# A change to a kernel

A Trainium2 kernel in raw Bass. Each change is traced through the code before it is run; then its result is given, and at the end why.

## The inputs

From the reference program:

~~~python
kernel_name = 'mk_vit_tower_d1_tok_img1024_r4_b50127'
~~~

The reference program's inputs, by name, type and shape:

~~~text
x: float32 [64, 3, 96, 96]
L0_tok_W: float32 [256, 768]
L0_tok_b: float32 [256]
L0_tok_class_token: float32 [1, 1, 256]
L0_tok_pos_embedding: float32 [1, 37, 256]
L0_attn_Wq: float32 [256, 256]
L0_attn_bq: float32 [256]
L0_attn_Wk: float32 [256, 256]
L0_attn_bk: float32 [256]
L0_attn_Wv: float32 [256, 256]
L0_attn_bv: float32 [256]
L0_attn_Wo: float32 [256, 256]
L0_attn_bo: float32 [256]
L0_attn_R: float32 [16, 16]
L0_ffn_rms_w: float32 [256]
L0_ffn_gate_w: float32 [8, 256]
L0_ffn_W1: float32 [8, 256, 1024]
L0_ffn_b1: float32 [8, 1024]
L0_ffn_W2: float32 [8, 1024, 256]
L0_ffn_b2: float32 [8, 256]
~~~

## The kernel

This version passes the check below. Parts that the changes do not touch are left out, as marked.

~~~python
from contextlib import ExitStack
import concourse.bass as bass
from concourse import mybir
F32 = mybir.dt.float32
F32R = mybir.dt.float32r
I32 = mybir.dt.int32
ALU = mybir.AluOpType
ACT = mybir.ActivationFunctionType
AX = mybir.AxisListType
P = 128
IMGS, N = 64, 37
T = IMGS * N
NT = -(-T // P)
D = 256
KD = D // P
PIX = 768
KP = PIX // P
HD = 16
GI = 8
NG = IMGS // GI
GC = GI * N
SL = 64
NE, FF = 8, 1024
KF = FF // P
NS = (T + NE * (P - 1)) // P
LN_EPS, RMS_EPS, Z_EPS = 1e-5, 1e-6, 1e-8
KB = 1024
def pipeline(eng, n, skew, body, first=None, by=2, start=0):
    lo = first or (skew + 1 + by) // by * by
    hi = n // by * by
    for i in range(start, lo):
        body(i, i % by)
    with eng.Fori(lo // by, hi // by) as j:
        for u in range(by):
            body(by * j + u, u)
    for i in range(hi, n + skew):
        body(i, i % by)
def inside(i, n):
    return not isinstance(i, int) or 0 <= i < n
def after(eng, sem, count):
    if not isinstance(count, int) or count > 0:
        eng.wait_ge(sem, count)
def settle(eng, sem, count, settled, value):
    if not isinstance(count, int):
        eng.wait_ge(settled, value)
    eng.wait_ge(sem, count)
def vit_kernel(nc, xin, w_all, Rm, tok_b, cls_tok, pos, small_d, bo, W1, b1, W2, b2, consts, ids, out):
    with ExitStack() as ctx:
        def at(name, shape, dt, offset):
            return nc.alloc_sbuf_tensor_at(name, shape, dt, offset=offset)
        def sem(name):
            return ctx.enter_context(nc.semaphore(name))
        arena_bytes = 212832
        base = -(-nc.sbuf_base // 32) * 32
        ctx.enter_context(nc.sbuf_tensor("arena", [P, arena_bytes // 4], F32))
        class Region:
            def __init__(self, start, end):
                self.at, self.end = start, end
            def put(self, name, shape, dt):
                size = 4
                for s in shape[1:]:
                    size *= s
                size = -(-size // 32) * 32
                t = at(name, shape, dt, base + self.at)
                self.at += size
                assert self.at <= self.end, (name, self.at, self.end)
                return t
        EB = 4 * (KD * FF + KF * D)
        wff = at("wff", [P, NE, KD * FF + KF * D], F32, base)
        WEMB = KP * D
        WQKV = 3 * KD * D
        top0 = NE * EB
# ... lines 73 to 82 left out
        s_sb = mid.put("s_sb", [P, KD, GC], F32)
        late1 = Region(6 * EB, top0)
        w_raw = late1.put("w_raw", [P, WEMB + WQKV + KD * D], F32)
        x_lo = [late1.put(f"x_lo{p}", [P, KP, P], F32R) for p in range(2)]
# ... lines 87 to 90 left out
        tab_tmp = late1.put("tab_tmp", [P, D], F32R)
        late2 = Region(6 * EB, top0)
        outT = late2.put("outT", [P, KD, NT * P], F32)
        kv_sb = late2.put("kv_sb", [P, 2, 2, 4 * P], F32)
        vt = [late2.put("vt0", [P, KD, GI, SL], F32), vt1]
        top = Region(top0, arena_bytes)
        cst = top.put("cst", [P, 5 * P + 2], F32)
        ident, mask = cst[:, 0:P], cst[:, P:2 * P]
        upper, ones = cst[:, 2 * P:3 * P], cst[:, 3 * P:4 * P]
        iota = cst[:, 4 * P:5 * P]
        valid = cst[:, 5 * P:5 * P + 1]
        id1 = top.put("id1", [P, NT], F32)
        small = top.put("small", [P, (3 + 1 + NE) * KD], F32)
        b_c = small[:, 0:3 * KD].rearrange("p (a k) -> p a k", k=KD)
        rms_c = small[:, 3 * KD:4 * KD]
        gate_sb = small[:, 4 * KD:].rearrange("p (k e) -> p k e", k=KD)
        b1_c = top.put("b1_c", [P, NE, KF], F32)
        eps_ln = top.put("eps_ln", [P, 1], F32)
        eps_n = top.put("eps_n", [P, 1], F32)
        eps_z = top.put("eps_z", [P, 1], F32)
        gate_rms = top.put("gate_rms", [P, KD, NE], F32)
        upper_r = top.put("upper_r", [P, P], F32R)
        unit = top.put("unit", [P, NE * NT], F32)
        mr = top.put("mr", [P, NT, 2], F32)
        std = top.put("std", [P, 2], F32)
        rstd = top.put("rstd", [P, 2], F32)
        mvt = [top.put(f"mvt{p}", [P, 2], F32) for p in range(2)]
        bn = [top.put(f"bn{p}", [P, 6], F32) for p in range(2)]
        gidx = top.put("gidx", [P, NS], I32)
        sidx = top.put("sidx", [P, NS], I32)
        slot_score = top.put("slot_score", [P, NS], F32)
        gi = [top.put(f"gi{p}", [P, 1], I32) for p in range(2)]
        si = [top.put(f"si{p}", [P, 1], I32) for p in range(2)]
        spare = top.put("spare", [P, 1], F32)
        e_tile = top.put("e_tile", [P, NS], I32)
        t19_0 = top.put("t19_0", [P, NT], F32)
        t19_1 = top.put("t19_1", [P, NT], F32)
        t19_2 = top.put("t19_2", [P, NT], F32)
        h_start = top.at
        h_tok = top.put("h_tok", [P, NT, D], F32)
        bias_start = top.at
        w1_s = [top.put(f"w1_s{p}", [P, KD, FF], F32) for p in range(2)]
        top.at += NE // 2 * FF * 4
        b2_bc = top.put("b2_bc", [P, NE, D], F32)
        work_start = top.at
        ph2 = Region(bias_start, work_start)
        wq_hi = ph2.put("wq_hi", [P, 3, KD, D], F32R)
        wq_lo = ph2.put("wq_lo", [P, 3, KD, D], F32R)
        blk = ph2.put("blk", [P, P], F32)
        r_hi = ph2.put("r_hi", [P, P], F32R)
        r_lo = ph2.put("r_lo", [P, P], F32R)
        q_hi = ph2.put("q_hi", [P, KD, GC], F32R)
        q_lo = ph2.put("q_lo", [P, KD, GC], F32R)
        k_hi = ph2.put("k_hi", [P, KD, GC], F32R)
        k_lo = ph2.put("k_lo", [P, KD, GC], F32R)
        kp = [ph2.put(f"kp{p}", [P, KD, GI, SL], F32) for p in range(2)]
        s_q = ph2.put("s_q", [P, KD, GC], F32)
        work = Region(work_start, arena_bytes)
        wo_hi = work.put("wo_hi", [P, KD, D], F32R)
        wo_lo = work.put("wo_lo", [P, KD, D], F32R)
        bo_split = work.put("bo_split", [P, D], F32R)
        ones_r = work.put("ones_r", [P, P], F32R)
        work2 = Region(work.at, arena_bytes)
        rbd_raw = ph2.put("rbd_raw", [P, P], F32)
        bo_raw = work2.put("bo_raw", [P, D], F32)
# ... lines 156 to 158 left out
        s_k = ph2.put("s_k", [P, KD, GC], F32)
        work3 = Region(work.at, arena_bytes)
        oh = [(ph2 if p < 2 else work3).put(f"oh{p}", [P, KD, P], F32R) for p in range(4)]
        ol = [(ph2 if p < 2 else work3).put(f"ol{p}", [P, KD, P], F32R) for p in range(4)]
        late3 = Region(6 * EB + 4 * KD * NT * P, top0)
        g_tok = [late3.put(f"g_tok{p}", [P, D], F32) for p in range(2)]
        gT = [late3.put(f"gT{p}", [P, KD, P], F32) for p in range(2)]
        R = NE * NT
        rw = Region(work_start, arena_bytes)
        sp_hot = rw.put("sp_hot", [P, NT, P], F32R)
        rr = Region(h_start, bias_start)
        first_max = rw.put("first_max", [P, NE, NT], F32)
        onehot = rw.put("onehot", [P, NE, NT], F32R)
# ... lines 172 to 174 left out
        mx = rw.put("mx", [P, NT], F32)
        t19 = [t19_0, t19_1, t19_2] + [rw.put(f"t19_{i}", [P, NT], F32) for i in range(3, 6)]
        slot_i = rw.put("slot_i", [P, NT], I32)
        st_i = rw.put("st_i", [P, NT], I32)
        sp_i = rw.put("sp_i", [P, NT], I32)
        t8 = [rw.put(f"t8_{i}", [P, NE], F32) for i in range(6)]
        t8i = rw.put("t8i", [P, NE], I32)
        t26 = [rw.put(f"t26_{i}", [P, NS], F32) for i in range(3)]
        cmp26 = rw.put("cmp26", [P, NS, NE], F32)
        st_hot = rr.put("st_hot", [P, NT, NS], F32)
        sc_hi = rw.put("sc_hi", [P, NT], F32R)
        payload = rr.put("payload", [P, NT, 3, NS], F32R)
        ffn_a, ffn_b = Region(h_start, bias_start), Region(work_start, arena_bytes)
        act_f = [ffn_a.put(f"act_f{p}", [P, KF, P], F32) for p in range(2)]
        h2c = [ffn_a.put(f"h2c{p}", [P, D], F32) for p in range(2)]
        y_sb = ffn_a.put("y_sb", [P, D], F32)
        row = [ffn_b.put(f"row{p}", [P, D + 2], F32) for p in range(2)]
        x_sb = [ffn_b.put(f"x_sb{p}", [P, D], F32) for p in range(2)]
        xT = [ffn_b.put(f"xT{p}", [P, KD, P], F32) for p in range(2)]
        o_sb = [ffn_b.put(f"o_sb{p}", [P, D], F32) for p in range(2)]
        bank = [ctx.enter_context(nc.psum_tensor(f"bank{i}", [P, 2, 512], F32)) for i in range(4)]
        def bk(i):
            return bank[i // 2][:, i % 2, :]
        rows_d = nc.dram_tensor("rows_scratch", [NT * P, D + 2], F32).ap()
        out_rows = out.rearrange("b n d -> (b n) d")
        s = {}
        for name in (
            "w_in0 w_in1 w_rest_in tab_in cst_in zeroed w_emb_hi w_emb_lo w_hi w_split tab_sum tab_hi tab_lo tab_done blk_done rbd_zero r_in "
            "x_in0 x_in1 x_in2 x_in3 x_hi_ready x_lo_ready emb_half emb_mm h_ready bn_done var_ready std_ready rstd_ready xhat_ready "
            "xhat_T xn_hi_ready xn_lo_ready tail_zero bo_hi bo_ready "
            "v_mm q_mm k_mm v_ready q_hi_ready q_lo_ready sq_ready k_hi_ready k_lo_ready sk_ready fq_mm fk_mm "
            "qp_ready kp_ready pair_T pair_ready kv_mm kv_ready z_ready s_mm o_mm s_copied out_ready "
            "oh_ready ol_ready wo_mm h2_bn h2_mv h2_std h2_rstd h2_kept mr_saved g_ready h2_saved gate_done gT_mm gT_ready logits_mm "
            "rt rt_act rt_pe st_hot_ready hot_ready hot_mm payload_ready payload_pool gather_table tables "
            "wff_in bias_in "
            "gi_ready si_ready row_in0 row_in1 x_ready row_copied x_T xT_ready w1_a w1_b s1_mm pre_act act_ready s2_mm y_ready o_ready "
            "o_saved0 o_saved1"
        ).split():
            s[name] = sem(name)
        S = type("S", (), s)
        x_in = [S.x_in0, S.x_in1, S.x_in2, S.x_in3]
        row_in, o_saved = [S.row_in0, S.row_in1], [S.o_saved0, S.o_saved1]
        block = ctx.enter_context(nc.Block())
        PIECES = {NT - 3: 2, NT - 2: 0, NT - 1: 1, NT: 3}
        def piece(wq, wo, c):
            return wq[:, c, :, :].rearrange("p k d -> p (k d)") if c < 3 else wo[:].rearrange("p k d -> p (k d)")
        CST = 16 * 6
        WO_BANK = (0, 1, 5, 6)
        HB = KP // 2
        @block.sync
        def _(sp):
            def load_x(i, p):
                after(sp, S.x_lo_ready, 2 * (i - 3))
                sp.dma_start(x_raw[p][:], xin[bass.ds(i, 1)].rearrange("a p k t -> (a p) k t")
                             if not isinstance(i, int) else xin[i]).then_inc(x_in[p], 16)
            wh = HB * D
            sp.dma_start(w_raw[:, 0:wh], w_all[:, 0:wh]).then_inc(S.w_in0, 16)
            load_x(0, 0)
            sp.dma_start(w_raw[:, wh:WEMB], w_all[:, wh:WEMB]).then_inc(S.w_in1, 16)
            for o in (0, 64):
                sp.dma_start(tab_raw[o:o + N, :], pos[0]).then_inc(S.tab_in, 16)
                sp.dma_start(tab_add[o:o + 1, :], cls_tok[0]).then_inc(S.tab_in, 16)
                sp.dma_start(tab_add[o + 1:o + N, :], tok_b[None, :].broadcast_to([N - 1, D])).then_inc(S.tab_in, 16)
            load_x(1, 1)
            load_x(2, 2)
            sp.dma_start(cst[:], consts).then_inc(S.cst_in, 16)
            load_x(3, 3)
            sp.dma_start(small[:], small_d).then_inc(S.cst_in, 16)
            sp.dma_start(id1[:], ids).then_inc(S.cst_in, 16)
            sp.dma_start(b1_c[:], b1).then_inc(S.cst_in, 16)
            for o in (0, 64):
                sp.dma_start(bo_raw[o:o + 1, :], bo[None, :]).then_inc(S.cst_in, 16)
            sp.dma_start(w_raw[:, WEMB:], w_all[:, WEMB:]).then_inc(S.w_rest_in, 16)
            sp.wait_ge(S.rbd_zero, 1)
            for h in range(P // HD):
                sp.dma_start(rbd_raw[h * HD:(h + 1) * HD, h * HD:(h + 1) * HD], Rm).then_inc(S.r_in, 16)
            with sp.Fori(1, NT // 4) as j:
                for p in range(4):
                    load_x(4 * j + p, p)
            for i in range(NT // 4 * 4, NT):
                load_x(i, i % 4)
            def load_expert(e, done):
                sp.dma_start(wff[:, e, 0:KD * FF].rearrange("p (k f) -> p k f", k=KD),
                             W1[e].rearrange("(k p) f -> p k f", p=P)).then_inc(done, 16)
                sp.dma_start(wff[:, e, KD * FF:].rearrange("p (k d) -> p k d", k=KF),
                             W2[e].rearrange("(k p) d -> p k d", p=P)).then_inc(done, 16)
            sp.wait_ge(S.xn_lo_ready, NT)
            load_expert(0, S.wff_in)
            load_expert(1, S.wff_in)
            load_expert(5, S.wff_in)
            sp.wait_ge(S.out_ready, NG)
            for e in range(2, 5):
                load_expert(e, S.wff_in)
            for c in range(5):
                i, n = 4 * c, min(4, NT - 4 * c)
                sp.wait_ge(S.h2_kept, i + n)
                sp.dma_start(rows_d[i * P:(i + n) * P, 0:D].rearrange("(i p) d -> p i d", p=P),
                             h_tok[:, i:i + n, :]).then_inc(S.h2_saved, 16)
            sp.wait_ge(S.g_ready, NT)
            sp.dma_start(rows_d[:, D:].rearrange("(i p) d -> p i d", p=P), mr[:]).then_inc(S.mr_saved, 16)
            sp.dma_start(b2_bc[:], b2[None].broadcast_to([P, NE, D])).then_inc(S.bias_in, 16)
            sp.wait_ge(S.logits_mm, NT)
            for e in range(6, NE):
                load_expert(e, S.wff_in)
        @block.gpsimd
        def _(pool):
            nc.gpsimd.memset(rbd_raw[:], 0.0).then_inc(S.rbd_zero, 1)
            for p in range(2):
                nc.gpsimd.memset(kp[p][:, :, :, N:], 0.0).then_inc(S.zeroed, 1)
            nc.gpsimd.memset(vt[1][:, :, :, N:], 0.0).then_inc(S.zeroed, 1)
            nc.gpsimd.memset(eps_ln[:], LN_EPS).then_inc(S.zeroed, 1)
            nc.gpsimd.memset(eps_n[:], RMS_EPS * LN_EPS)
            nc.gpsimd.memset(spare[:], 0.0)
            nc.gpsimd.memset(unit[:], 1.0)
            nc.gpsimd.memset(eps_z[:], Z_EPS).then_inc(S.zeroed, 1)
            def body(i, p):
                for h in range(2):
                    settle(pool, S.x_hi_ready, 2 * i + h + 1, S.cst_in, CST)
                    after(pool, S.emb_mm if h else S.emb_half, i - 1)
                    ks = slice(h * HB, h * HB + HB)
                    nc.gpsimd.tensor_tensor(x_lo[p % 2][:, ks, :], x_raw[p][:, ks, :], x_hi[p % 2][:, ks, :].bitcast(F32),
                                            ALU.subtract).then_inc(S.x_lo_ready, 1)
            pipeline(pool, NT, 0, body, by=4)
            pool.wait_ge(S.xn_lo_ready, NT)
            nc.gpsimd.memset(vt[0][:, :, :, N:], 0.0).then_inc(S.tail_zero, 1)
            nc.gpsimd.memset(outT[:, :, T:], 0.0).then_inc(S.tail_zero, 1)
            def low_out(i, p):
                settle(pool, S.oh_ready, i + 1, S.cst_in, CST)
                after(pool, S.wo_mm, i - 3)
                nc.gpsimd.tensor_tensor(ol[p][:], outT[:, :, bass.ds(i * P, P)], oh[p][:].bitcast(F32),
                                        ALU.subtract).then_inc(S.ol_ready, 1)
            pipeline(pool, NT, 0, low_out, by=4)
            pool.wait_ge(S.st_hot_ready, 1)
            for c, val in ((0, id1[:]), (2, t19_2[:])):
                nc.gpsimd.tensor_tensor(payload[:, :, c, :], st_hot[:], val[:, :, None].broadcast_to([P, NT, NS]),
                                        ALU.mult).then_inc(S.payload_pool, 1)
            pool.wait_ge(S.h2_saved, 16 * 5)
            pool.wait_ge(S.mr_saved, 16)
            def gather(t, p):
                pool.wait_ge(S.gather_table, 1)
                after(pool, S.x_ready, t - 1)
                after(pool, S.row_copied, t - 1)
                after(pool, row_in[p], 16 * (t // 2))
                nc.gpsimd.tensor_copy(gi[p][:], gidx[:, bass.ds(t, 1)]).then_inc(S.gi_ready, 1)
                pool.wait_ge(S.gi_ready, t + 1)
                nc.gpsimd.tensor_tensor(spare[:], spare[:], spare[:], ALU.add)
                nc.gpsimd.indirect_dma_start(
                    row[p][:], None, rows_d, bass.IndirectOffsetOnAxis(ap=gi[p][:, 0:1], axis=0)
                ).then_inc(row_in[p], 16)
            def scatter(t, p):
                if isinstance(t, int):
                    pool.wait_ge(S.tables, 1)
                settle(pool, S.o_ready, t + 1, S.tables, 1)
                after(pool, o_saved[p], 16 * (t // 2))
                nc.gpsimd.tensor_copy(si[p][:], sidx[:, bass.ds(t, 1)]).then_inc(S.si_ready, 1)
                pool.wait_ge(S.si_ready, t + 1)
                nc.gpsimd.tensor_tensor(spare[:], spare[:], spare[:], ALU.add)
                nc.gpsimd.indirect_dma_start(
                    out_rows, bass.IndirectOffsetOnAxis(ap=si[p][:, 0:1], axis=0), o_sb[p][:], None,
                    bounds_check=T - 1, oob_is_err=False).then_inc(o_saved[p], 16)
            def body4(t, p):
                if inside(t, NS):
                    gather(t, p)
                if inside(t - 3, NS):
                    scatter(t - 3, 1 - p)
            pipeline(pool, NS, 3, body4)
            pool.wait_ge(S.o_saved0, 16 * (NS // 2))
            pool.wait_ge(S.o_saved1, 16 * (NS // 2))
        @block.scalar
        def _(act):
            def w_half(h):
                act.wait_ge(S.w_in1 if h else S.w_in0, 16)
                nc.scalar.copy(wemb_hi[:, h * HB:(h + 1) * HB, :].rearrange("p k d -> p (k d)"),
                               w_raw[:, h * HB * D:(h + 1) * HB * D]).then_inc(S.w_emb_hi, 1)
            w_half(0)
            def body(i, p):
                if inside(i, NT):
                    act.wait_ge(x_in[p], 16 * (i // 4 + 1))
                    for h in range(2):
                        after(act, S.emb_mm if h else S.emb_half, i - 1)
                        ks = slice(HB, KP + 1) if h else slice(0, HB)
                        nc.scalar.copy(x_hi[p % 2][:, ks, :], x_raw[p][:, ks, :]).then_inc(S.x_hi_ready, 1)
                    if isinstance(i, int) and i == 0:
                        w_half(1)
# ... lines 359 to 366 left out
                if inside(j, NT):
                    act.wait_ge(S.xhat_T, j + 1)
                    nc.scalar.copy(xn_hi[:, :, bass.ds(j * P, P)],
                                   bk(3 - p % 2)[:, 0:D].rearrange("p (k t) -> p k t", k=KD)).then_inc(S.xn_hi_ready, 1)
                if isinstance(i, int) and i in PIECES:
                    act.wait_ge(S.w_rest_in, 16)
                    c = PIECES[i]
                    nc.scalar.copy(piece(wq_hi, wo_hi, c), w_raw[:, WEMB + c * KD * D:WEMB + (c + 1) * KD * D]).then_inc(S.w_hi, 1)
                    if c == 3:
                        act.wait_ge(S.r_in, 16 * (P // HD))
                        nc.scalar.mul(r_hi[:], rbd_raw[:], 0.25).then_inc(S.w_hi, 1)
            pipeline(act, NT, 3, body, 4, 4)
            def proj(g, mm, pair, hi, hi_ready, sq, sq_ready, bias_row, free):
                act.wait_ge(mm, g + 1)
                after(act, free, g)
                for m in range(KD):
                    ins = nc.scalar.activation(hi[:, m, :], bank[pair][:, m, 0:GC], ACT.Identity,
                                               bias=b_c[:, bias_row, m:m + 1])
                ins.then_inc(hi_ready, 1)
                for m in range(KD):
                    ins = nc.scalar.activation(sq[:, m, :], bank[pair][:, m, 0:GC], ACT.Square,
                                               bias=b_c[:, bias_row, m:m + 1])
                ins.then_inc(sq_ready, 1)
            def pairs(g, js):
                for j in js:
                    act.wait_ge(S.pair_T, 4 * g + j + 1)
                    after(act, S.kv_mm, 4 * g + j - 1)
                    nc.scalar.copy(kv_t[j % 2][:], bk(6 + j % 2)).then_inc(S.pair_ready, 1)
            def residual(i, p):
                q = p % 2
                if inside(i, NT):
                    after(act, S.wo_mm, i - 3)
                    nc.scalar.copy(oh[p][:], outT[:, :, bass.ds(i * P, P)]).then_inc(S.oh_ready, 1)
                j = i - 2
                if inside(j, NT):
# ... lines 402 to 408 left out
                if inside(j, NT):
                    act.wait_ge(S.gT_mm, j + 1)
                    nc.scalar.copy(gT[1 - q][:].rearrange("p k t -> p (k t)"), bk(3 - q)[:, 0:D]).then_inc(S.gT_ready, 1)
            def attend(i, p):
                g, h = i, i - 1
# ... lines 414 to 417 left out
                if inside(h, NG):
                    act.wait_ge(S.s_mm, h + 1)
                    after(act, S.out_ready, h)
                    nc.scalar.activation(s_sb[:], bank[2][:, :, 0:GC], ACT.Identity, bias=eps_z[:, 0:1],
                                         scale=-2.0 * HD).then_inc(S.s_copied, 1)
                if inside(g, NG):
# ... lines 424 to 430 left out
                if inside(g, NG):
                    act.wait_ge(S.fq_mm, g + 1)
                    after(act, S.o_mm, g - 1)
                    nc.scalar.activation(qp[p][:], bank[0][:, :, 0:GC], ACT.Exp).then_inc(S.qp_ready, 1)
                    act.wait_ge(S.fk_mm, g + 1)
                    after(act, S.kv_mm, 4 * (g - 1))
                    nc.scalar.activation(kp[p][:, :, :, 0:N], bank[1][:, :, 0:GC].rearrange("p m (b t) -> p m b t", b=GI),
                                         ACT.Exp).then_inc(S.kp_ready, 1)
            pipeline(act, NG, 1, attend, 2)
            act.wait_ge(S.kv_mm, 4 * NG)
            act.wait_ge(S.tail_zero, 2)
            residual(2, 2)
            act.wait_ge(S.out_ready, NG)
            pipeline(act, NT, 3, residual, 4, 4, start=3)
            act.wait_ge(S.rt, 3)
            nc.scalar.activation(rt2[:], rt1[:], ACT.Exp).then_inc(S.rt_act, 1)
            def body4(i, p):
                q = 1 - p
                t = i - 1
                if inside(t, NS):
                    e = act.value_load(e_tile[0:1, bass.ds(t, 1)], min_val=0, max_val=NE - 1)
                    after(act, S.s1_mm, t - 1)
                    nc.scalar.copy(w1_s[q][:, 0, :], wff[:, bass.ds(e, 1), 0:FF].rearrange("p a n -> p (a n)")).then_inc(S.w1_a, 1)
                def silu(t):
                    if inside(t, NS):
                        act.wait_ge(S.pre_act, t + 1)
                        nc.scalar.activation(act_f[p][:], act_f[p][:], ACT.Silu).then_inc(S.act_ready, 1)
                def rows(t):
                    if inside(t, NS):
                        act.wait_ge(S.x_T, t + 1)
                        after(act, S.s1_mm, t - 1)
                        for k in range(KD):
                            ins = nc.scalar.mul(xT[q][:, k, :], bk(6)[:, k * P:(k + 1) * P], rms_c[:, k:k + 1])
                        ins.then_inc(S.xT_ready, 1)
                rows(i - 1)
                silu(i - 2)
            act.wait_ge(S.tables, 1)
            act.wait_ge(S.wff_in, 16 * 2 * NE)
            pipeline(act, NS, 3, body4)
        @block.vector
        def _(dve):
            V = nc.vector
            V.memset(tab[:].bitcast(F32), 0.0).then_inc(S.tab_done, 1)
            for h in range(2):
                dve.wait_ge(S.w_emb_hi, h + 1)
                V.tensor_tensor(wemb_lo[:, h * HB:(h + 1) * HB, :].rearrange("p k d -> p (k d)"),
                                w_raw[:, h * HB * D:(h + 1) * HB * D],
                                wemb_hi[:, h * HB:(h + 1) * HB, :].rearrange("p k d -> p (k d)").bitcast(F32),
                                ALU.subtract).then_inc(S.w_emb_lo, 1)
            dve.wait_ge(S.tab_in, 96)
            for o in (0, 64):
# ... lines 482 to 488 left out
            V.tensor_tensor(tab[64:64 + N, :], tab_raw[64:64 + N, :], tab_tmp[64:64 + N, :].bitcast(F32),
                            ALU.subtract).then_inc(S.tab_done, 1)
            def body(i, p):
                j = i - 1
# ... lines 493 to 500 left out
                if inside(j, NT):
# ... lines 502 to 506 left out
                    V.tensor_scalar(xhat[p][:], h_tok[:, bass.ds(j, 1), :].rearrange("p a d -> p (a d)"),
                                    mvt[p][:, 0:1], rstd[:, p:p + 1],
                                    ALU.subtract, ALU.mult).then_inc(S.xhat_ready, 1)
                j = i - 3
                if inside(j, NT):
                    dve.wait_ge(S.xn_hi_ready, j + 1)
                    V.tensor_tensor(xn_lo[:, :, bass.ds(j * P, P)],
                                    bk(3 - p)[:, 0:D].rearrange("p (k t) -> p k t", k=KD),
                                    xn_hi[:, :, bass.ds(j * P, P)].bitcast(F32), ALU.subtract).then_inc(S.xn_lo_ready, 1)
                if isinstance(i, int) and i in PIECES:
                    c = PIECES[i]
                    dve.wait_ge(S.w_hi, i - (NT - 3) + 1)
                    V.tensor_tensor(piece(wq_lo, wo_lo, c), w_raw[:, WEMB + c * KD * D:WEMB + (c + 1) * KD * D],
                                    piece(wq_hi, wo_hi, c).bitcast(F32), ALU.subtract).then_inc(S.w_split, 1)
                    if c == 3:
                        dve.wait_ge(S.w_hi, 5)
                        V.scalar_tensor_tensor(r_lo[:], rbd_raw[:], 0.25, r_hi[:].bitcast(F32), ALU.mult,
                                               ALU.subtract).then_inc(S.w_split, 1)
            pipeline(dve, NT, 3, lambda i, p: body(i, p % 2), 4, 4)
            V.tensor_scalar(blk[:], mask, -0.5 / HD, None, ALU.mult).then_inc(S.blk_done, 1)
# ... lines 527 to 534 left out
            V.tensor_tensor(bo_split[64:65, :], bo_raw[64:65, :], bo_tmp[64:65, :].bitcast(F32),
                            ALU.subtract).then_inc(S.bo_ready, 1)
            def low_part(g, pair, bias_row, hi, hi_ready, other, lo, lo_ready, free):
                dve.wait_ge(hi_ready, g + 1)
                dve.wait_ge(other, g + 1)
                after(dve, free, g)
                for m in range(KD):
                    ins = V.scalar_tensor_tensor(lo[:, m, :], bank[pair][:, m, 0:GC], b_c[:, bias_row, m:m + 1],
                                                 hi[:, m, :].bitcast(F32), ALU.add, ALU.subtract)
                ins.then_inc(lo_ready, 1)
            def mask_kv(g, p, half_i):
                dve.wait_ge(S.kv_mm, 4 * g + 2 * half_i + 2)
                after(dve, S.o_mm, g)
                for u in range(2):
                    ins = V.tensor_tensor(kv_sb[:, half_i, u, :].rearrange("p (a c) -> p a c", a=4),
                                          bk(4 + u).rearrange("p (a c) -> p a c", a=4),
                                          mask[:, None, :].broadcast_to([P, 4, P]), ALU.mult)
                ins.then_inc(S.kv_ready, 1)
# ... lines 553 to 579 left out
            def stats(i, p):
# ... lines 581 to 588 left out
                if inside(j, NT):
# ... lines 590 to 595 left out
                    V.tensor_scalar(g_tok[q][:], h_tok[:, bass.ds(j, 1), :].rearrange("p a d -> p (a d)"),
                                    mvt[q][:, 0:1], mvt[q][:, 1:2],
                                    ALU.subtract, ALU.mult).then_inc(S.g_ready, 1)
            pipeline(dve, NT, 2, stats, 4, 4)
            def it(x):
                return x[:, None, :].broadcast_to([P, NE, NT])
            def ex(x):
                return x[:, :, None].broadcast_to([P, NE, NT])
# ... lines 604 to 606 left out
            def r(name, ins):
                done[name] = len(done) + 1
                ins.then_inc(S.rt, 1)
            def need(name):
                dve.wait_ge(S.rt, done[name])
# ... lines 612 to 639 left out
            r("before", V.tensor_tensor(tot[:], rt1[:], tot[:], ALU.subtract))
# ... lines 641 to 689 left out
            need("e")
            r("e_tile", V.tensor_scalar(e_tile[:], t26[0][:], float(NE - 1), None, ALU.min))
            dve.wait_ge(S.hot_mm, NT)
            V.tensor_scalar(gidx[:], bk(7)[:, 0:NS], -1.0, 0.0, ALU.add, ALU.max).then_inc(S.gather_table, 1)
            r("empty", V.tensor_scalar(t26[1][:], bk(7)[:, 0:NS], 0.0, 4096.0, ALU.is_equal, ALU.mult))
            r("score_part", V.tensor_copy(t26[2][:], bk(7)[:, NS:2 * NS]))
            need("empty")
            r("sidx", V.scalar_tensor_tensor(sidx[:], bk(7)[:, 0:NS], -1.0, t26[1][:], ALU.add, ALU.add))
            need("score_part")
            V.tensor_tensor(slot_score[:], bk(7)[:, 2 * NS:3 * NS], t26[2][:], ALU.add).then_inc(S.tables, 1)
            def body4(i, p):
                q = 1 - p
                t = i - 1
                if inside(t, NS):
                    e = dve.value_load(e_tile[0:1, bass.ds(t, 1)], min_val=0, max_val=NE - 1)
                    after(dve, S.s1_mm, t - 1)
                    V.tensor_copy(w1_s[q][:, 1, :], wff[:, bass.ds(e, 1), FF:2 * FF].rearrange("p a n -> p (a n)")).then_inc(S.w1_b, 1)
                t = i - 2
                if inside(t, NS):
                    e = dve.value_load(e_tile[0:1, bass.ds(t, 1)], min_val=0, max_val=NE - 1)
                    dve.wait_ge(S.s1_mm, t + 1)
                    after(dve, S.s2_mm, t - 1)
                    V.tensor_tensor(act_f[p][:], bank[p][:].rearrange("p a (b t) -> p (a b) t", t=P),
                                    b1_c[:, bass.ds(e, 1), :].rearrange("p a k -> p (a k)")[:, :, None].broadcast_to([P, KF, P]),
                                    ALU.add).then_inc(S.pre_act, 1)
                t = i - 3
                if inside(t, NS):
                    e = dve.value_load(e_tile[0:1, bass.ds(t, 1)], min_val=0, max_val=NE - 1)
                    dve.wait_ge(S.s2_mm, t + 1)
                    V.tensor_tensor(y_sb[:], bk(7)[:, 0:D], b2_bc[:, bass.ds(e, 1), :].rearrange("p a d -> p (a d)"),
                                    ALU.add).then_inc(S.y_ready, 1)
                    dve.wait_ge(S.y_ready, t + 1)
                    after(dve, o_saved[q], 16 * (t // 2))
                    V.scalar_tensor_tensor(o_sb[q][:], y_sb[:], slot_score[:, bass.ds(t, 1)], h2c[q][:],
                                           ALU.mult, ALU.add).then_inc(S.o_ready, 1)
                t = i - 1
                if inside(t, NS):
                    dve.wait_ge(row_in[q], 16 * (t // 2 + 1))
                    after(dve, S.o_ready, t - 1)
                    V.tensor_copy(h2c[q][:], row[q][:, 0:D]).then_inc(S.row_copied, 1)
                if inside(i, NS):
                    dve.wait_ge(row_in[p], 16 * (i // 2 + 1))
                    after(dve, S.x_T, i - 1)
                    V.tensor_scalar(x_sb[p][:], row[p][:, 0:D], row[p][:, D:D + 1], row[p][:, D + 1:D + 2],
                                    ALU.subtract, ALU.mult).then_inc(S.x_ready, 1)
            dve.wait_ge(S.tables, 1)
            dve.wait_ge(S.wff_in, 16 * 2 * NE)
            dve.wait_ge(S.bias_in, 16)
            pipeline(dve, NS, 3, body4)
        @block.tensor
        def _(pe):
            def mm(o, lhsT, rhs, first, last):
                return nc.tensor.matmul(o, lhsT, rhs, start=first, stop=last, skip_group_check=True)
            def mm3(o, w, x, first, last):
                mm(o, w[1], x[0], first, False)
                mm(o, w[0], x[1], False, False)
                return mm(o, w[0], x[0], False, last)
            def project(g, which, pair):
                for m in range(KD):
                    for k in range(KD):
                        ins = mm3(bank[pair][:, m, 0:GC],
                                  (wq_hi[:, which, k, m * P:(m + 1) * P], wq_lo[:, which, k, m * P:(m + 1) * P]),
                                  (xn_hi[:, k, bass.ds(g * GC, GC)], xn_lo[:, k, bass.ds(g * GC, GC)]),
                                  k == 0, k == KD - 1)
                return ins
            def stage1(i, p):
                if inside(i, NT):
                    after(pe, S.h_ready, i - 1)
                    after(pe, S.bn_done, i - 1)
                    for k in range(KP):
                        if k % HB == 0:
                            pe.wait_ge(S.x_lo_ready, 2 * i + k // HB + 1)
                            if isinstance(i, int) and i == 0:
                                pe.wait_ge(S.w_emb_lo, k // HB + 1)
                        ins = mm3(bk(p)[:, 0:D], (x_hi[p][:, k, :], x_lo[p][:, k, :]),
                                  (wemb_hi[:, k, :], wemb_lo[:, k, :]), k == 0, False)
                        if k == HB - 1:
                            ins.then_inc(S.emb_half, 1)
                    if isinstance(i, int) and i == 0:
                        pe.wait_ge(S.tab_done, 2)
                    mm(bk(p)[:, 0:D], x_hi[p][:, KP, :], tab[:], False, True).then_inc(S.emb_mm, 1)
                if isinstance(i, int) and i == NT:
                    pe.wait_ge(S.w_split, 1)
# ... lines 773 to 788 left out
            def feature(pair, hi, lo, sq, between=None):
                for m in range(KD):
                    o = bank[pair][:, m, 0:GC]
                    for n, (w, x) in enumerate(((r_lo, hi), (r_hi, lo), (r_hi, hi), (blk, sq))):
                        ins = mm(o, w[:], x[:, m, :], n == 0, n == 3)
                        if between:
                            between(4 * m + n)
                return ins
            def output(h, ph, n):
                b, m = n // KD, n % KD
                if n == 0:
                    pe.wait_ge(S.kv_ready, 2 * h + 1)
                    pe.wait_ge(S.pair_ready, 4 * h + 4)
                if n == GI:
                    pe.wait_ge(S.kv_ready, 2 * h + 2)
                c = (b // 2 % 2) * 2 * P + m * P
                return mm(bk(6 + m)[:, b * N:(b + 1) * N], kv_sb[:, b // 4, b % 2, c:c + P],
                          qp[ph][:, m, b * N:(b + 1) * N], True, True)
            def pair_T(g, p, j):
                pe.wait_ge(S.kp_ready, g + 1)
                pe.wait_ge(S.v_ready, g + 1)
                after(pe, S.pair_ready, 4 * g + j - 1)
                if j < 2:
                    after(pe, S.out_ready, g)
                o = bk(6 + j % 2)
                for c, buf in enumerate((vt[p], kp[p])):
                    for m in range(KD):
                        ins = nc.tensor.transpose(o[:, (2 * c + m) * P:(2 * c + m + 1) * P], buf[:, m, 2 * j:2 * j + 2, :].rearrange("p b t -> p (b t)"),
                                                  ident)
                ins.then_inc(S.pair_T, 1)
            def pair_kv(g, j):
                pe.wait_ge(S.pair_ready, 4 * g + j + 1)
                if j == 2:
                    pe.wait_ge(S.kv_ready, 2 * g + 1)
                for u in range(2):
                    for m in range(KD):
                        ins = mm(bk(4 + u)[:, ((j % 2) * 2 + m) * P:((j % 2) * 2 + m + 1) * P],
                                 kv_t[j % 2][64 * u:64 * u + N, (2 + m) * P:(3 + m) * P],
                                 kv_t[j % 2][64 * u:64 * u + N, m * P:(m + 1) * P], True, True)
                ins.then_inc(S.kv_mm, 1)
# ... lines 829 to 911 left out
            pe.wait_ge(S.rt, 7)
            mm(bk(5)[:, 0:R], upper_r[:], onehot[:].rearrange("p e i -> p (e i)"), True, True)
            mm(bk(6)[:, 0:R], ones_r[:], onehot[:].rearrange("p e i -> p (e i)"), True, True).then_inc(S.rt_pe, 1)
            pe.wait_ge(S.payload_ready, 1)
            pe.wait_ge(S.payload_pool, 2)
            for i in range(NT):
                if i in (0, NT // 2):
                    pe.wait_ge(S.hot_ready, 1 if i == 0 else 2)
                mm(bk(7)[:, 0:3 * NS], sp_hot[:, i, :], payload[:, i, :, :].rearrange("p c s -> p (c s)"),
                   i == 0, i == NT - 1).then_inc(S.hot_mm, 1)
            def x_T(t, p):
                pe.wait_ge(S.x_ready, t + 1)
                after(pe, S.xT_ready, t)
                for k in range(KD):
                    ins = nc.tensor.transpose(bk(6)[:, k * P:(k + 1) * P], x_sb[p][:, k * P:(k + 1) * P], ident)
                ins.then_inc(S.x_T, 1)
            def weights(e, start, n):
                return wff[:, bass.ds(e, 1), start:start + n].rearrange("p a n -> p (a n)")
            def body4(i, p):
                q = 1 - p
                if isinstance(i, int) and i == 2:
                    x_T(1, 1)
                t = i - 2
                if inside(t, NS):
                    pe.wait_ge(S.xT_ready, t + 1)
                    pe.wait_ge(S.w1_a, t + 1)
                    pe.wait_ge(S.w1_b, t + 1)
                    after(pe, S.pre_act, t - 1)
                    for f in range(KF):
                        for k in range(KD):
                            ins = mm(bank[p][:, f // 4, f % 4 * P:(f % 4 + 1) * P], w1_s[p][:, k, f * P:(f + 1) * P],
                                     xT[p][:, k, :], k == 0, k == KD - 1)
                    ins.then_inc(S.s1_mm, 1)
                if inside(i - 1, NS) and not (isinstance(i, int) and i == 2):
                    x_T(i - 1, q)
                t = i - 3
                if inside(t, NS):
                    e = pe.value_load(e_tile[0:1, bass.ds(t, 1)], min_val=0, max_val=NE - 1)
                    after(pe, S.o_ready, t)
                    pe.wait_ge(S.act_ready, t + 1)
                    for k in range(KF):
                        ins = mm(bk(7)[:, 0:D], act_f[q][:, k, :], weights(e, KD * FF + k * D, D), k == 0, k == KF - 1)
                    ins.then_inc(S.s2_mm, 1)
            pe.wait_ge(S.tables, 1)
            pipeline(pe, NS, 3, body4)
def kernel(**inputs):
    import numpy as np
    import concourse.bacc as bacc
    from concourse.bass_utils import run_bass_kernel_spmd
    f = np.float32
    def blocks(w):
        k, m = w.shape
        return np.ascontiguousarray(w.reshape(k // P, P, m).transpose(1, 0, 2).reshape(P, -1))
    x = np.asarray(inputs["x"])
    patches = np.zeros((PIX, IMGS, N), x.dtype)
# ... lines 967 to 976 left out
    w_all = np.concatenate([blocks(np.asarray(inputs[n]).T) for n in
                            ("L0_tok_W", "L0_attn_Wq", "L0_attn_Wk", "L0_attn_Wv", "L0_attn_Wo")], axis=1)
    head = np.arange(P) // HD
    consts = np.concatenate([
        np.eye(P, dtype=f), (head[:, None] == head[None, :]).astype(f),
        (np.arange(P)[:, None] < np.arange(P)[None, :]).astype(f), np.ones((P, P), f),
        np.tile(np.arange(P, dtype=f), (P, 1)),
        np.tile((np.arange(P) < T - (NT - 1) * P).astype(f)[:, None], (1, 2))], axis=1)
# ... lines 985 to 998 left out
    args = [nc.dram_tensor(k, v.shape, mybir.dt.from_np(v.dtype), kind="ExternalInput").ap() for k, v in arrays.items()]
    out = nc.dram_tensor("out", (IMGS, N, D), F32, kind="ExternalOutput").ap()
# ... lines 1001 to 1004 left out
~~~

## The check

Each version is built for the chip and then run in the instruction-level simulator with its race detector on. The run must end, and the outputs must be finite and agree with the reference within bounds. A version can fail by a data race, a semaphore race, a deadlock, NaN or inf, wrong values, a read of memory that it has not written, or a refusal by the build. The simulator fills memory that was never written with NaN and refuses most reads of bytes that still belong to an earlier tile.

## Change 1, to the kernel above

~~~diff
--- before.py
+++ after.py
@@ -129,8 +129,8 @@
         h_start = top.at
         h_tok = top.put("h_tok", [P, NT, D], F32)
         bias_start = top.at
-        w1_s = [top.put(f"w1_s{p}", [P, KD, FF], F32) for p in range(2)]
-        top.at += NE // 2 * FF * 4
+        w2_hi = [top.put(f"w2_hi{p}", [P, KF, D], F32R) for p in range(2)]
+        w2_lo = [top.put(f"w2_lo{p}", [P, KF, D], F32R) for p in range(2)]
         b2_bc = top.put("b2_bc", [P, NE, D], F32)
         work_start = top.at
         ph2 = Region(bias_start, work_start)
@@ -184,14 +184,16 @@
         st_hot = rr.put("st_hot", [P, NT, NS], F32)
         sc_hi = rw.put("sc_hi", [P, NT], F32R)
         payload = rr.put("payload", [P, NT, 3, NS], F32R)
-        ffn_a, ffn_b = Region(h_start, bias_start), Region(work_start, arena_bytes)
-        act_f = [ffn_a.put(f"act_f{p}", [P, KF, P], F32) for p in range(2)]
-        h2c = [ffn_a.put(f"h2c{p}", [P, D], F32) for p in range(2)]
-        y_sb = ffn_a.put("y_sb", [P, D], F32)
+        ffn_a, ffn_b, ffn_c = Region(h_start, bias_start), Region(work_start, arena_bytes), Region(work_start, arena_bytes)
+        w1_s = ffn_a.put("w1_s", [P, KD, FF], F32)
+        act_hi = [ffn_a.put("act_hi0", [P, KF, P], F32R), ffn_a.put("act_hi1", [P, KF, P], F32R)]
+        xT = [ffn_a.put("xT0", [P, KD, P], F32), ffn_b.put("xT1", [P, KD, P], F32)]
         row = [ffn_b.put(f"row{p}", [P, D + 2], F32) for p in range(2)]
-        x_sb = [ffn_b.put(f"x_sb{p}", [P, D], F32) for p in range(2)]
-        xT = [ffn_b.put(f"xT{p}", [P, KD, P], F32) for p in range(2)]
-        o_sb = [ffn_b.put(f"o_sb{p}", [P, D], F32) for p in range(2)]
+        x_sb = ffn_b.put("x_sb", [P, D], F32)
+        act_lo = [ffn_b.put(f"act_lo{p}", [P, KF, P], F32R) for p in range(2)]
+        h2c = [ffn_b.put(f"h2c{p}", [P, D], F32) for p in range(2)]
+        o_sb = ffn_b.put("o_sb", [P, D], F32)
+        act_f = ffn_c.put("act_f", [P, KF, P], F32)
         bank = [ctx.enter_context(nc.psum_tensor(f"bank{i}", [P, 2, 512], F32)) for i in range(4)]
         def bk(i):
             return bank[i // 2][:, i % 2, :]
@@ -207,13 +209,13 @@
             "oh_ready ol_ready wo_mm h2_bn h2_mv h2_std h2_rstd h2_kept mr_saved g_ready h2_saved gate_done gT_mm gT_ready logits_mm "
             "rt rt_act rt_pe st_hot_ready hot_ready hot_mm payload_ready payload_pool gather_table tables "
             "wff_in bias_in "
-            "gi_ready si_ready row_in0 row_in1 x_ready row_copied x_T xT_ready w1_a w1_b s1_mm pre_act act_ready s2_mm y_ready o_ready "
-            "o_saved0 o_saved1"
+            "gi_ready si_ready row_in0 row_in1 x_ready row_copied x_T xT_ready w1_a w1_b w2_hi_ready w2_lo_ready s1_mm pre_act act_ready act_hi_ready act_lo_ready s2_mm y_ready o_ready "
+            "o_saved"
         ).split():
             s[name] = sem(name)
         S = type("S", (), s)
         x_in = [S.x_in0, S.x_in1, S.x_in2, S.x_in3]
-        row_in, o_saved = [S.row_in0, S.row_in1], [S.o_saved0, S.o_saved1]
+        row_in = [S.row_in0, S.row_in1]
         block = ctx.enter_context(nc.Block())
         PIECES = {NT - 3: 2, NT - 2: 0, NT - 1: 1, NT: 3}
         def piece(wq, wo, c):
@@ -325,21 +327,25 @@
                 if isinstance(t, int):
                     pool.wait_ge(S.tables, 1)
                 settle(pool, S.o_ready, t + 1, S.tables, 1)
-                after(pool, o_saved[p], 16 * (t // 2))
+                after(pool, S.o_saved, 16 * t)
                 nc.gpsimd.tensor_copy(si[p][:], sidx[:, bass.ds(t, 1)]).then_inc(S.si_ready, 1)
                 pool.wait_ge(S.si_ready, t + 1)
                 nc.gpsimd.tensor_tensor(spare[:], spare[:], spare[:], ALU.add)
                 nc.gpsimd.indirect_dma_start(
-                    out_rows, bass.IndirectOffsetOnAxis(ap=si[p][:, 0:1], axis=0), o_sb[p][:], None,
-                    bounds_check=T - 1, oob_is_err=False).then_inc(o_saved[p], 16)
+                    out_rows, bass.IndirectOffsetOnAxis(ap=si[p][:, 0:1], axis=0), o_sb[:], None,
+                    bounds_check=T - 1, oob_is_err=False).then_inc(S.o_saved, 16)
             def body4(t, p):
                 if inside(t, NS):
                     gather(t, p)
+                if inside(t - 2, NS):
+                    settle(pool, S.act_hi_ready, t - 2 + 1, S.gather_table, 1)
+                    after(pool, S.s2_mm, t - 2 - 1)
+                    nc.gpsimd.tensor_tensor(act_lo[p][:], act_f[:], act_hi[p][:].bitcast(F32),
+                                            ALU.subtract).then_inc(S.act_lo_ready, 1)
                 if inside(t - 3, NS):
                     scatter(t - 3, 1 - p)
             pipeline(pool, NS, 3, body4)
-            pool.wait_ge(S.o_saved0, 16 * (NS // 2))
-            pool.wait_ge(S.o_saved1, 16 * (NS // 2))
+            pool.wait_ge(S.o_saved, 16 * NS)
         @block.scalar
         def _(act):
             def w_half(h):
@@ -446,15 +452,24 @@
             nc.scalar.activation(rt2[:], rt1[:], ACT.Exp).then_inc(S.rt_act, 1)
             def body4(i, p):
                 q = 1 - p
+                t = i - 2
+                if inside(t, NS):
+                    e = act.value_load(e_tile[0:1, bass.ds(t, 1)], min_val=0, max_val=NE - 1)
+                    after(act, S.s2_mm, t - 1)
+                    nc.scalar.copy(w2_hi[p][:].rearrange("p k d -> p (k d)"),
+                                   wff[:, bass.ds(e, 1), KD * FF:].rearrange("p a n -> p (a n)")).then_inc(S.w2_hi_ready, 1)
                 t = i - 1
                 if inside(t, NS):
                     e = act.value_load(e_tile[0:1, bass.ds(t, 1)], min_val=0, max_val=NE - 1)
-                    after(act, S.s1_mm, t - 1)
-                    nc.scalar.copy(w1_s[q][:, 0, :], wff[:, bass.ds(e, 1), 0:FF].rearrange("p a n -> p (a n)")).then_inc(S.w1_a, 1)
+                    after(act, S.s1_mm, t)
+                    nc.scalar.copy(w1_s[:, 0, :], wff[:, bass.ds(e, 1), 0:FF].rearrange("p a n -> p (a n)")).then_inc(S.w1_a, 1)
                 def silu(t):
                     if inside(t, NS):
                         act.wait_ge(S.pre_act, t + 1)
-                        nc.scalar.activation(act_f[p][:], act_f[p][:], ACT.Silu).then_inc(S.act_ready, 1)
+                        nc.scalar.activation(act_f[:], act_f[:], ACT.Silu).then_inc(S.act_ready, 1)
+                        act.wait_ge(S.act_ready, t + 1)
+                        after(act, S.s2_mm, t - 1)
+                        nc.scalar.copy(act_hi[p][:], act_f[:]).then_inc(S.act_hi_ready, 1)
                 def rows(t):
                     if inside(t, NS):
                         act.wait_ge(S.x_T, t + 1)
@@ -699,28 +714,35 @@
             V.tensor_tensor(slot_score[:], bk(7)[:, 2 * NS:3 * NS], t26[2][:], ALU.add).then_inc(S.tables, 1)
             def body4(i, p):
                 q = 1 - p
+                t = i - 2
+                if inside(t, NS):
+                    e = dve.value_load(e_tile[0:1, bass.ds(t, 1)], min_val=0, max_val=NE - 1)
+                    dve.wait_ge(S.w2_hi_ready, t + 1)
+                    V.tensor_tensor(w2_lo[p][:].rearrange("p k d -> p (k d)"),
+                                    wff[:, bass.ds(e, 1), KD * FF:].rearrange("p a n -> p (a n)"),
+                                    w2_hi[p][:].rearrange("p k d -> p (k d)").bitcast(F32), ALU.subtract).then_inc(S.w2_lo_ready, 1)
                 t = i - 1
                 if inside(t, NS):
                     e = dve.value_load(e_tile[0:1, bass.ds(t, 1)], min_val=0, max_val=NE - 1)
-                    after(dve, S.s1_mm, t - 1)
-                    V.tensor_copy(w1_s[q][:, 1, :], wff[:, bass.ds(e, 1), FF:2 * FF].rearrange("p a n -> p (a n)")).then_inc(S.w1_b, 1)
+                    after(dve, S.s1_mm, t)
+                    V.tensor_copy(w1_s[:, 1, :], wff[:, bass.ds(e, 1), FF:2 * FF].rearrange("p a n -> p (a n)")).then_inc(S.w1_b, 1)
                 t = i - 2
                 if inside(t, NS):
                     e = dve.value_load(e_tile[0:1, bass.ds(t, 1)], min_val=0, max_val=NE - 1)
                     dve.wait_ge(S.s1_mm, t + 1)
-                    after(dve, S.s2_mm, t - 1)
-                    V.tensor_tensor(act_f[p][:], bank[p][:].rearrange("p a (b t) -> p (a b) t", t=P),
+                    after(dve, S.act_lo_ready, t)
+                    V.tensor_tensor(act_f[:], bank[p][:].rearrange("p a (b t) -> p (a b) t", t=P),
                                     b1_c[:, bass.ds(e, 1), :].rearrange("p a k -> p (a k)")[:, :, None].broadcast_to([P, KF, P]),
                                     ALU.add).then_inc(S.pre_act, 1)
                 t = i - 3
                 if inside(t, NS):
                     e = dve.value_load(e_tile[0:1, bass.ds(t, 1)], min_val=0, max_val=NE - 1)
                     dve.wait_ge(S.s2_mm, t + 1)
-                    V.tensor_tensor(y_sb[:], bk(7)[:, 0:D], b2_bc[:, bass.ds(e, 1), :].rearrange("p a d -> p (a d)"),
+                    V.tensor_tensor(bk(7)[:, 0:D], bk(7)[:, 0:D], b2_bc[:, bass.ds(e, 1), :].rearrange("p a d -> p (a d)"),
                                     ALU.add).then_inc(S.y_ready, 1)
                     dve.wait_ge(S.y_ready, t + 1)
-                    after(dve, o_saved[q], 16 * (t // 2))
-                    V.scalar_tensor_tensor(o_sb[q][:], y_sb[:], slot_score[:, bass.ds(t, 1)], h2c[q][:],
+                    after(dve, S.o_saved, 16 * t)
+                    V.scalar_tensor_tensor(o_sb[:], bk(7)[:, 0:D], slot_score[:, bass.ds(t, 1)], h2c[q][:],
                                            ALU.mult, ALU.add).then_inc(S.o_ready, 1)
                 t = i - 1
                 if inside(t, NS):
@@ -729,8 +751,8 @@
                     V.tensor_copy(h2c[q][:], row[q][:, 0:D]).then_inc(S.row_copied, 1)
                 if inside(i, NS):
                     dve.wait_ge(row_in[p], 16 * (i // 2 + 1))
-                    after(dve, S.x_T, i - 1)
-                    V.tensor_scalar(x_sb[p][:], row[p][:, 0:D], row[p][:, D:D + 1], row[p][:, D + 1:D + 2],
+                    after(dve, S.x_T, i)
+                    V.tensor_scalar(x_sb[:], row[p][:, 0:D], row[p][:, D:D + 1], row[p][:, D + 1:D + 2],
                                     ALU.subtract, ALU.mult).then_inc(S.x_ready, 1)
             dve.wait_ge(S.tables, 1)
             dve.wait_ge(S.wff_in, 16 * 2 * NE)
@@ -923,10 +945,8 @@
                 pe.wait_ge(S.x_ready, t + 1)
                 after(pe, S.xT_ready, t)
                 for k in range(KD):
-                    ins = nc.tensor.transpose(bk(6)[:, k * P:(k + 1) * P], x_sb[p][:, k * P:(k + 1) * P], ident)
+                    ins = nc.tensor.transpose(bk(6)[:, k * P:(k + 1) * P], x_sb[:, k * P:(k + 1) * P], ident)
                 ins.then_inc(S.x_T, 1)
-            def weights(e, start, n):
-                return wff[:, bass.ds(e, 1), start:start + n].rearrange("p a n -> p (a n)")
             def body4(i, p):
                 q = 1 - p
                 if isinstance(i, int) and i == 2:
@@ -939,18 +959,19 @@
                     after(pe, S.pre_act, t - 1)
                     for f in range(KF):
                         for k in range(KD):
-                            ins = mm(bank[p][:, f // 4, f % 4 * P:(f % 4 + 1) * P], w1_s[p][:, k, f * P:(f + 1) * P],
+                            ins = mm(bank[p][:, f // 4, f % 4 * P:(f % 4 + 1) * P], w1_s[:, k, f * P:(f + 1) * P],
                                      xT[p][:, k, :], k == 0, k == KD - 1)
                     ins.then_inc(S.s1_mm, 1)
                 if inside(i - 1, NS) and not (isinstance(i, int) and i == 2):
                     x_T(i - 1, q)
                 t = i - 3
                 if inside(t, NS):
-                    e = pe.value_load(e_tile[0:1, bass.ds(t, 1)], min_val=0, max_val=NE - 1)
                     after(pe, S.o_ready, t)
-                    pe.wait_ge(S.act_ready, t + 1)
+                    pe.wait_ge(S.w2_lo_ready, t + 1)
+                    pe.wait_ge(S.act_lo_ready, t + 1)
                     for k in range(KF):
-                        ins = mm(bk(7)[:, 0:D], act_f[q][:, k, :], weights(e, KD * FF + k * D, D), k == 0, k == KF - 1)
+                        ins = mm3(bk(7)[:, 0:D], (act_hi[q][:, k, :], act_lo[q][:, k, :]),
+                                  (w2_hi[q][:, k, :], w2_lo[q][:, k, :]), k == 0, k == KF - 1)
                     ins.then_inc(S.s2_mm, 1)
             pe.wait_ge(S.tables, 1)
             pipeline(pe, NS, 3, body4)
~~~

### Trace

1. Hunks in order.
 - Layout: `w1_s` and the `top.at` gap become `w2_hi`/`w2_lo` pairs.
 - FFN buffers: `w1_s`, `x_sb`, `o_sb` and `act_f` become single; `act_hi`/`act_lo` pairs are new; `xT` is split over two regions; `act_f` goes to a new `ffn_c`.
 - Semaphores: `w2_hi_ready`, `w2_lo_ready`, `act_hi_ready` and `act_lo_ready` are added; `o_saved0/1` merge into `o_saved`.
 - Pool: scatter waits `16 * t`; an `act_lo` subtract is added.
 - Scalar: `w2_hi` copy, `w1_s` half copy, `act_hi` copy.
 - Vector: `w2_lo` subtract, single `act_f`, `bk(7)` updated in place, single `o_sb` and `x_sb`.
 - Tensor: single `x_sb` and `w1_s`; stage 2 uses `mm3`.

2. Space under `top`. T = 2368, NT = 19, NS = 26. The old pair took 16384 plus a gap of 16384; the new four take 4 × 8192 = 32768, so `work_start` stays. `ffn_a` has 19 × 256 × 4 = 19456 and holds 8192 + 8192 + 1024 = 17408. For `ffn_b`: top0 = 8 × 16384 = 131072, leaving 81760. The small tables from `cst` to `t19_2` add up to 5632; `h_tok` 19456, the w2 buffers 32768 and `b2_bc` 8192 bring it to 66048. That leaves 15712. `ffn_b` takes 1024 (`xT1`) + 2 × 1056 (`row`) + 1024 + 8192 + 2048 + 1024 = 15424. It fits with 288 bytes left, so neither assertion in `put` fires.

3. `ffn_c` is `Region(work_start, arena_bytes)`, the same start as `ffn_b`. Hence `act_f` covers bytes 0 to 4096 of the work area. In `ffn_b`, `xT1` is 0–1024, `row0` 1024–2080, `row1` 2080–3136, `x_sb` 3136–4160. So `act_f` lies over `xT1`, both rows and nearly all of `x_sb`. The question is whether their lifetimes are kept apart by waits.

4. Trip i = 2 (p = 0). The pool runs `gather(2, 0)`, which waits on `gather_table`, `x_ready` 1, `row_copied` 1 and `row_in[0]` 16, then its DMA writes `row0`. Vector at i = 2 waits `w2_hi_ready` 1, then `s1_mm` 1, and writes `act_f` for t = 0; `after(dve, S.act_lo_ready, 0)` emits nothing. Only at the end of the body does it wait `row_in[0]` 32. `s1_mm` 1 needs `xT_ready` 1, `w1_a` 1, `w1_b` 1; none of these follows the DMA of `gather(2)`. The gather's waits do not follow `pre_act`. The DMA write of `row0` and the vector write of `act_f` over the same bytes therefore have no order.

5. Could another access chain close it? The vector `wait_ge(row_in[p], 16 * (i // 2 + 1))` for row 2 stands after the `act_f` write, and gather's next wait on vector concerns later trips. Nothing closes it in trip 2. Further, `row1` is read at i = 2 by the `h2c` copy for tile 1 after `act_f` was written over it on the same engine, so even a lucky order destroys that row.

6. The same trip on scalar: `rows(1)` waits `x_T` 2 and `after(act, S.s1_mm, 0)`, which emits nothing, and writes `xT[1]` at bytes 0–1024. Scalar has just passed `after(act, S.s1_mm, 1)` for `w1_s`, which vector's `act_f` write also follows. No wait between `rows(1)` and `pre_act` 1 exists: two engines write the same bytes unordered. `silu(0)` afterwards reads `act_f` through those bytes. Vector at the end of i = 2 also writes `x_sb` for tile 2 after `x_T` 2, while scalar may be running Silu over bytes 3136–4096; `pre_act` orders silu after the first vector write only.

7. A middle trip, i = 10: `gather(10)` needs `x_ready` 9 and `row_copied` 9, both finished in vector trip 9. Vector's `act_f` write for tile 8 needs `s1_mm` 9 and `act_lo_ready` 8. Pool issues gather 10 after `act_lo` of tile 7, yet its DMA completes at any later time, so the pair stays unordered. In the last trips, i = 26 and up, gathers cease, but the earlier conflicts already exist.

8. Could a deadlock come first? PE trip i needs `x_ready`, `w1_a` and `w1_b` from trip i−1, and `w2_lo_ready` and `act_lo_ready` i−2 from trip i−1. Scalar's `w1_s` copy in trip i waits `s1_mm` i−1, which PE issues in trip i from trip i−1 inputs. Pool's `act_lo` of i−2 waits `act_hi_ready` i−1, following `pre_act` i−1, which follows `s1_mm` i−1 and `act_lo_ready` i−2. Scatter i−3 needs `o_ready` i−2, resting on `s2_mm` from inputs already made. In trip 2, `x_T(1, 1)` comes before stage 1 and needs only `x_ready` 2 and `xT_ready` 1. No cycle.

9. Remaining places. Single `w1_s`: copies wait for `s1_mm` of the preceding tile. `w2_hi`/`w2_lo` reuse is closed by `s2_mm` t−1 and its chain through `w2_hi_ready`. `o_saved` at 16t: the next scatter is issued only after the full earlier count, so increments do not mix. `o_sb` reuse waits the same count. `bk(7)` in place: the second vector op waits `y_ready`, PE waits `o_ready`; each vector op has one PSUM input. Pool's `act_lo` reads SBUF only, which the Trainium skill requires, since GpSimd cannot reach PSUM. Stage-2 operands are all F32R and written by copy or subtract into F32R.

10. Weighing: the build has room and no cycle, so the run reaches the FFN loop. There the overlay of `act_f` on `row`, `xT1` and `x_sb` gives unordered accesses from trip 2 by DMA, vector and scalar, on every schedule. Values would be wrong too, but the race detector should meet the unordered pair first. Forecast: a data race.

Verdict before the run: it fails with a data race (chance of passing: 3 in 100).

### Result

The version failed with a data race.

~~~text
RaceCondition: Single-core race (core 0)
WRITE(act_f_185) without proper synchronization with prior op WRITE(xT1_176) which is Activation instruction #286, but this WRITE is only synchronized with Activation instructions through #284.
Prior Instruction I-1294 : ACT Activation wait:S[x_T]>=2 out=[dt.float32@xT1_176_set:[[256, 128], [1, 128]]] in=[dt.float32@bank3_set:[[1024, 128], [1, 128]], 0, dt.float32@small_76_set+6:[[24, 128], [1, 1]], 0] func=ActivationFunctionType.Identity 
Current Instruction I-2382 : DVE TensorTensor out=[dt.float32@act_f_185_set:[[1024, 128], [1, 1024]]] in=[dt.float32@bank0_set:[[1024, 128], [1, 1024]], dt.float32@b1_c_77_set:R[DVE_tmp_2387][[64, 128], [1, 8], [0, 128]]] op=AluOpType.add  update:S[pre_act]++1
~~~

## Trying a fix

Steps 3 and 6 found it. In the message, DVE's I-2382 writes `act_f`, ordered behind Activation only through #284; Activation #286 (I-1294, `x_T` >= 2) writes `xT1`. Steps 4 and 5 cover `row`. `act_f` needs bytes of its own; making `act_lo` single frees exactly 4096.

~~~diff
--- before.py
+++ after.py
@@ -185,5 +185,5 @@
         sc_hi = rw.put("sc_hi", [P, NT], F32R)
         payload = rr.put("payload", [P, NT, 3, NS], F32R)
-        ffn_a, ffn_b, ffn_c = Region(h_start, bias_start), Region(work_start, arena_bytes), Region(work_start, arena_bytes)
+        ffn_a, ffn_b = Region(h_start, bias_start), Region(work_start, arena_bytes)
         w1_s = ffn_a.put("w1_s", [P, KD, FF], F32)
         act_hi = [ffn_a.put("act_hi0", [P, KF, P], F32R), ffn_a.put("act_hi1", [P, KF, P], F32R)]
@@ -191,8 +191,8 @@
         row = [ffn_b.put(f"row{p}", [P, D + 2], F32) for p in range(2)]
         x_sb = ffn_b.put("x_sb", [P, D], F32)
-        act_lo = [ffn_b.put(f"act_lo{p}", [P, KF, P], F32R) for p in range(2)]
+        act_lo = ffn_b.put("act_lo", [P, KF, P], F32R)
+        act_f = ffn_b.put("act_f", [P, KF, P], F32)
         h2c = [ffn_b.put(f"h2c{p}", [P, D], F32) for p in range(2)]
         o_sb = ffn_b.put("o_sb", [P, D], F32)
-        act_f = ffn_c.put("act_f", [P, KF, P], F32)
         bank = [ctx.enter_context(nc.psum_tensor(f"bank{i}", [P, 2, 512], F32)) for i in range(4)]
         def bk(i):
@@ -340,6 +340,6 @@
                 if inside(t - 2, NS):
                     settle(pool, S.act_hi_ready, t - 2 + 1, S.gather_table, 1)
-                    after(pool, S.s2_mm, t - 2 - 1)
-                    nc.gpsimd.tensor_tensor(act_lo[p][:], act_f[:], act_hi[p][:].bitcast(F32),
+                    after(pool, S.s2_mm, t - 2)
+                    nc.gpsimd.tensor_tensor(act_lo[:], act_f[:], act_hi[p][:].bitcast(F32),
                                             ALU.subtract).then_inc(S.act_lo_ready, 1)
                 if inside(t - 3, NS):
@@ -971,5 +971,5 @@
                     pe.wait_ge(S.act_lo_ready, t + 1)
                     for k in range(KF):
-                        ins = mm3(bk(7)[:, 0:D], (act_hi[q][:, k, :], act_lo[q][:, k, :]),
+                        ins = mm3(bk(7)[:, 0:D], (act_hi[q][:, k, :], act_lo[:, k, :]),
                                   (w2_hi[q][:, k, :], w2_lo[q][:, k, :]), k == 0, k == KF - 1)
                     ins.then_inc(S.s2_mm, 1)
~~~

`act_f` no longer shares bytes with `xT1`, `row` or `x_sb`, and `ffn_b` still totals 15424 of 15712. The single `act_lo` of tile t waits for `s2_mm` t, so the preceding stage 2 has read it. That stage needs only the earlier `act_lo` and work of earlier trips, so no cycle arises. The remaining risk is a second fault in the new buffers that this overlay hid. Chance of passing: 86 in 100.

The patched version passed the check.

The run confirms that `act_f` in `ffn_b` with a single `act_lo` clears the race, and the check met no second fault; the patched version was not run on a chip. The patch cures the fault. It gives up the second `act_lo`, so the subtract of tile t now awaits stage 2 of tile t−1 instead of t−2. Moving `h2c` into the 2048 bytes left in `ffn_a` would pay for only half of the 4096 bytes; with the 288 spare, a second `act_lo` would still lack 1760.

## Why change 1 failed

The deciding rule comes from the message and the code: accesses by two engines to the same bytes, at least one of them a write, need waits that order them. Before the change the regions themselves gave the protection: `act_f` lay in `ffn_a`, while the rows, `x_sb` and `xT` lay in `ffn_b`.

A chip would meet the fault too: by the code, `act_f` overwrites `row1` before the same engine copies it to `h2c[1]`, whatever the timing.

The trace in hindsight. Step 3 found the overlay; step 6 named the very pair of the message.

One slip, in step 7: "`x_ready` 9 and `row_copied` 9, both finished in vector trip 9". `x_ready` reaches 9 in trip 8 (tile 8); only `row_copied` 9 falls in trip 9. The finding there stands.

The result settles that the build accepted the layout. The `row`, `x_sb` and Silu conflicts of steps 4 to 6 were not reported, so the failing run does not show them, but they follow from the code; the patched version's disjoint buffers have none of them. It keeps the semaphores of steps 8 and 9, apart from a stricter `s2_mm` wait for `act_lo`, and passed.

To carry over. When a change opens a second allocator at a start address already in use, compare the byte ranges of the two and, for every overlapping pair, find the waits that separate their lifetimes, within a pipelined trip and from one trip to the next.
